# A change to a kernel

A Trainium2 kernel in raw Bass. Each change is traced through the code before it is run; then its result is given, and at the end why.

## The inputs

From the reference program:

~~~python
kernel_name = 'mk_audio_tower_d1_tok_audfeat512_r4_d92cd5'
~~~

The reference program's inputs, by name, type and shape:

~~~text
x: float32 [16, 750, 128]
L0_tok_W1: float32 [128, 512]
L0_tok_b1: float32 [512]
L0_tok_W2: float32 [512, 512]
L0_tok_b2: float32 [512]
L0_tok_W3: float32 [512, 1]
L0_tok_b3: float32 [1]
L0_attn_gamma: float32 [128]
L0_attn_beta: float32 [128]
L0_attn_wq1: float32 [512, 128]
L0_attn_wqd: float32 [512, 3]
L0_attn_wk1: float32 [512, 128]
L0_attn_wkd: float32 [512, 3]
L0_attn_wv1: float32 [512, 128]
L0_attn_wvd: float32 [512, 3]
L0_attn_wout: float32 [128, 512]
L0_ffn_gate_w: float32 [128, 16]
L0_ffn_w1: float32 [16, 128, 512]
L0_ffn_b1: float32 [16, 512]
L0_ffn_w2: float32 [16, 512, 128]
L0_ffn_b2: float32 [16, 128]
L0_ffn_sw1: float32 [128, 512]
L0_ffn_sb1: float32 [512]
L0_ffn_sw2: float32 [512, 128]
L0_ffn_sb2: float32 [128]
~~~

## The kernel

This version passes the check below. Parts that the changes do not touch are left out, as marked.

~~~python
import concourse.bass as bass
from concourse import mybir
from contextlib import ExitStack
F32 = mybir.dt.float32
F32R = mybir.dt.float32r
I32 = mybir.dt.int32
U32 = mybir.dt.uint32
BF16 = mybir.dt.bfloat16
ALU = mybir.AluOpType
ACT = mybir.ActivationFunctionType
AX_X = mybir.AxisListType.X
B, T, C = 16, 750, 128
N = T // 2
PT_ = 125
TT_, NT = T // PT_, N // PT_
D = 512
DC = D // 128
HEADS, DH = 8, 64
E = 16
TOK = B * N
CAP = TOK // E
NE = N + 1
ROW = C + E
GE = E // 2
TEMP, EPS = 1e-5, 1e-5
MASKED = 3.4028234663852886e38
BITS = 30
def slopes(heads):
    return [2.0 ** (-8.0 * (h + 1) / heads) for h in range(heads)]
def wait(eng, sem, value):
    if isinstance(value, int) and value <= 0:
        return
    eng.wait_ge(sem, value)
def wait_apart(eng, sem, value, passed):
    wait(eng, sem, value)
    if not isinstance(value, int):
        eng.sem_inc(passed, 1)
# ... lines 38 to 41 left out
def build(nc, x, tW1, tb1, tW2, tb2, tW3, tb3, gamma, beta, wq1, wqd, wk1, wkd, wv1, wvd, wout,
          gate_w, ew1, eb1, ew2, eb2, sw1, sb1, sw2, sb2, out):
    ctx = ExitStack()
    with ctx:
        ctx.enter_context(nc.allow_non_contiguous_dma(reason="short vectors, once"))
        def sb(name, shape, dt=F32):
            return ctx.enter_context(nc.sbuf_tensor(name, shape, dt))
        mid = ctx.enter_context(ExitStack())
        def sbm(name, shape, dt=F32):
            return mid.enter_context(nc.sbuf_tensor(name, shape, dt))
        def sem(name):
# ... lines 53 to 58 stand in the diff
        gammac = sb("gammac", [128, 1])
        betac = sb("betac", [128, 1])
        sb1c = sb("sb1c", [128, DC])
        mhalf = sb("mhalf", [PT_, NT])
        probsT = sb("probsT", [128, 2, N])
        thr = sb("thr", [128, 2], I32)
        cnt = sb("cnt", [128, 4])
        tries = sb("tries", [128, BITS // 2, 3], I32)
        same = sb("same", [128, 128])
        before = sb("before", [128, 128])
        tTall = sb("tTall", [128, TOK])
        Hall = sb("Hall", [PT_, B, NT, C])
# ... lines 71 to 88 left out
        HB = 1
# ... lines 90 to 116 left out
        s_xtp = sem("s_xnT_in_psum")
        s_xn = sem("s_xnT_ready")
# ... lines 119 to 125 stand in the diff
        wraw = tTall[:, at[1]:at[2]].rearrange("p (n m d) -> p n m d", n=3, m=DC)
        woraw = tTall[:, at[2]:at[3]]
        zrow = tTall[:B, 2 * DC * D:2 * DC * D + T]
        cs = tTall[:B, 2 * DC * D + T:2 * DC * D + 2 * T + 1]
        out_rows = out.rearrange("b n c -> (b n) c")
        def z_rows(first, end):
            return z_dram[2 * first:2 * end].rearrange("(b u) n -> b (u n)", u=2)
        def cumulate(dve, n, s_sig, s_zsum, upto):
            if upto == 1:
                dve.wait_ge(s_sig, 1)
                nc.vector.tensor_scalar(zrow[:n], zrow[:n], TEMP, None, ALU.add).then_inc(s_zsum, 1)
# ... lines 137 to 140 left out
            else:
# ... lines 142 to 145 left out
                nc.vector.tensor_tensor_scan(cs[:n, 1:T + 1], one_col[:n].broadcast_to([n, T]), zrow[:n], 0.0, ALU.mult,
                                             ALU.add).then_inc(s_zsum, 1)
# ... lines 148 to 186 left out
        def take_pooled(dve, m, ps):
            dve.wait_ge(s_ein, m + 1)
            wait(dve, s_lnp, 4 * m)
            nc.vector.tensor_copy(Hall[:, m], ps[:PT_, :NT * C].rearrange("p (t c) -> p t c", c=C)).then_inc(s_lnd, 1)
        def pooled_stats(dve, m):
            dve.wait_ge(s_lnd, LN * m + 1)
            for t in range(NT):
                nc.vector.bn_stats(lnstat[:, t], Hall[:, m, t]).then_inc(s_lnd, 1)
# ... lines 195 to 197 left out
        def normalise(pool, m):
            pool.wait_ge(s_lnd, LN * (m + 1))
            nc.gpsimd.tensor_scalar(lnve[:], lnmv[:, :, 1], 1.0 + EPS, EPS * EPS, ALU.mult, ALU.add).then_inc(s_lnp, 1)
# ... lines 201 to 206 left out
            nc.gpsimd.tensor_tensor(n2[:], n2[:], lnr[:, :, None].broadcast_to([PT_, NT, C]),
                                    ALU.mult).then_inc(s_lnp, 1)
# ... lines 209 to 213 left out
        def take_n2T(act, m, ps):
            act.wait_ge(s_xtp, m + 1)
            wait(act, s_xn, m)
            nc.scalar.activation(xnT[:], ps[:, :N], ACT.Identity, bias=betac[:, 0:1],
                                 scale=gammac[:, 0:1]).then_inc(s_xh, 1)
            nc.scalar.activation(xnThl[:, m % 2, 0, 2:XPAD], ps[:, :N], ACT.Identity,
                                 bias=betac[:, 0:1], scale=gammac[:, 0:1]).then_inc(s_xh, 1)
# ... lines 221 to 224 left out
        with ExitStack() as one:
            def sb_(name, shape, dt=F32):
                return one.enter_context(nc.sbuf_tensor(name, shape, dt))
            def sem(name):
                return one.enter_context(nc.semaphore(name))
# ... lines 230 to 284 left out
            def _(sp):
# ... lines 286 to 290 left out
                sp.dma_start(b3c[:], tb3.rearrange("(o n) -> o n", o=1).broadcast_to([B, 1])).then_inc(s_w, 16)
# ... lines 292 to 329 left out
            def _(pool):
# ... lines 331 to 367 left out
            def _(pe):
# ... lines 369 to 457 left out
            def _(act):
# ... lines 459 to 506 left out
            def _(dve):
                def split_x(g, p):
                    dve.wait_ge(s_xp, g + 1)
                    wait(dve, s_h1, 4 * g - 4)
                    nc.vector.tensor_copy(xThl[:, p, 0, :N], bank[p][:, :N]).then_inc(s_xt, 1)
# ... lines 512 to 542 left out
                def weigh(g, s, i):
                    p = s % 2
                    for c in range(DC):
                        dve.wait_ge(s_g2, 4 * g + c + 1)
                        if c == 0:
                            wait(dve, s_z, i)
                            nc.vector.tensor_scalar(zacc[:, s], h2[:, p, 0], w3c[:, 0:1], None,
                                                    ALU.mult).then_inc(s_za, 1)
                        else:
                            dve.wait_ge(s_za, 4 * g + c)
                            nc.vector.scalar_tensor_tensor(out=zacc[:, s], in0=h2[:, p, c], scalar=w3c[:, c:c + 1],
                                                           in1=zacc[:, s], op0=ALU.mult, op1=ALU.add).then_inc(s_za, 1)
                def copy_z(i):
                    dve.wait_ge(s_z, i + 1)
                    wait(dve, s_zs, 16 * i)
                    nc.vector.tensor_copy(zsb[:], bank[6][:, :N]).then_inc(s_zc, 1)
                for g in range(2 * B):
# ... lines 560 to 573 left out
                    if g == 3:
                        dve.wait_ge(s_sm, 1)
                        nc.vector.tensor_scalar(diff[:], diff[:], GE - 1, None, ALU.bitwise_and).then_inc(s_sm, 1)
# ... lines 577 to 616 left out
        with ExitStack() as two:
            def sb_(name, shape, dt=F32):
                return two.enter_context(nc.sbuf_tensor(name, shape, dt))
            def sem(name):
                return two.enter_context(nc.semaphore(name))
# ... lines 622 to 683 left out
            s_tts = sem("s_tT_stored")
            s_ps = sem("s_probsT_stored")
# ... lines 686 to 692 stand in the diff
            s_sig = sem("s_other_sigmoid_ready")
            s_zsum = sem("s_other_z_steps")
# ... lines 695 to 707 left out
            def _(sp):
                def body(b, u):
# ... lines 710 to 714 left out
                    if valid(m):
# ... lines 716 to 719 left out
                        for half in range(2):
                            sp.dma_start(probsT[m * GE:(m + 1) * GE, half], pTs[half * GE:(half + 1) * GE]
                                         ).then_inc(s_ps, 16)
                    m = b - 1
                    if valid(m):
                        sp.wait_ge(s_tt, m + 1)
                        sp.dma_start(tTall[:, bass.ds(m * N, N)], tT[:]).then_inc(s_tts, 16)
                sp.dma_start(z_dram[2 * B - 4:2 * B], zsb[0:128:32]).then_inc(s_zt, 16)
# ... lines 728 to 736 stand in the diff
                sp.wait_ge(s_tts, 16 * B)
            def pair_before(b, c, back):
# ... lines 739 to 742 left out
            def _(pe):
# ... lines 744 to 815 left out
                def transpose_tokens(src, done):
                    for t in range(NT):
                        last = nc.tensor.transpose(G2[:, t * PT_:(t + 1) * PT_], src[:, t, 0:C], ident[:PT_, :PT_])
                    last.then_inc(done, 1)
                def shared_h(j, q):
                    if (j, q) == (0, 0):
                        pe.wait_ge(s_v, 4 * B)
                        pe.wait_ge(s_vt, 4 * B)
                        pe.wait_ge(s_tts, 16 * HB)
# ... lines 825 to 909 left out
            def _(act):
# ... lines 911 to 925 left out
                def gelu_shared(j):
                    for m in range(DC):
                        act.wait_ge(s_sh, 4 * j + m + 1)
                        if (j, m) == (0, 0):
                            act.wait_ge(s_sp, 8 * B)
                        nc.scalar.activation(QK[:, j, m], (G0, G1)[m % 2][:, :N], ACT.Gelu_apprx_tanh,
                                             bias=sb1c[:, m:m + 1]).then_inc(s_shr, 1)
                def first_tap(m, c, q):
# ... lines 934 to 936 left out
                    nc.scalar.activation(tap0[:, q], (G0, G1)[q][:, 0:N], ACT.Copy,
                                         scale=qkd[:, q, c, 0:1]).then_inc(s_t0, 1)
                def body(b, u):
                    for h in range(HEADS):
# ... lines 941 to 956 left out
                        if part == 1 and valid(k):
                            act.wait_ge(s_vp, 4 * k + e + 1)
                            wait(act, s_vt1, 4 * k + e)
                            nc.scalar.activation(tap0[:, 2], G1[:, 0:N], ACT.Copy,
                                                 scale=vd[:, e, 0:1]).then_inc(s_vt0, 1)
# ... lines 962 to 992 left out
            def _(pool):
                nc.gpsimd.memset(P[:, :, 2 * N:PW], 0.0).then_inc(s_pad, 1)
                def rsqrt(ve, r, mv, grow_, eps, s, n):
                    nc.gpsimd.tensor_scalar(ve[:], mv[:, :, 1], grow_, eps, ALU.mult, ALU.add).then_inc(s, 1)
                    pool.wait_ge(s, n + 1)
                    nc.gpsimd.tensor_tensor(r[:], ve[:], mhalf[:], ALU.pow).then_inc(s, 1)
                def ln_apply(dst, m, mv, r, s, n):
# ... lines 1000 to 1002 left out
                    nc.gpsimd.tensor_tensor(dst[:, :, 0:C], dst[:, :, 0:C],
                                            r[:, :, None].broadcast_to([PT_, NT, C]), ALU.mult).then_inc(s, 1)
                def body(b, u):
                    for h in range(HEADS):
# ... lines 1007 to 1010 left out
                        if h == 5 and valid(b - 1):
# ... lines 1012 to 1018 left out
                            nc.gpsimd.tensor_tensor(Hall[:, m], Hall[:, m], sb2b[:, None, :].broadcast_to(
                                [PT_, NT, C]), ALU.add).then_inc(s_hb, 1)
                bodies(pool, body)
            @block.vector
            def _(dve):
# ... lines 1024 to 1040 left out
                def body(b, u):
                    for h in range(HEADS):
                        c, part = h // 2, h % 2
                        m, d = pair_before(b, c, 2)
                        if part == 1 and valid(m):
# ... lines 1046 to 1048 left out
                            nc.vector.tensor_tensor(OT[:, d].rearrange("p (t i) -> p t i", i=PT_),
                                                    bO[:, :N].rearrange("p (t i) -> p t i", i=PT_),
                                                    PT[:, d % 2, 1:4, N:TW], ALU.mult).then_inc(s_o, 1)
# ... lines 1052 to 1074 left out
                        if part == 0 and valid(m):
                            for q in range(2):
# ... lines 1077 to 1079 left out
                                nc.vector.scalar_tensor_tensor(out=tap1[:, q], in0=ps[:, 1:N + 1],
                                                               scalar=qkd[:, q, d, 1:2], in1=tap0[:, q],
                                                               op0=ALU.mult, op1=ALU.add).then_inc(s_t1, 1)
                                dve.wait_ge(s_t1, n + 1)
                                wait(dve, s_sp, 8 * (m - 1) + 2 * d + 2)
                                nc.vector.scalar_tensor_tensor(out=QK[:, q, d], in0=ps[:, 2:N + 2],
                                                               scalar=qkd[:, q, d, 2:3], in1=tap1[:, q],
                                                               op0=ALU.mult, op1=ALU.add).then_inc(s_qk, 1)
                        if h == 0 and valid(b - 2):
# ... lines 1089 to 1094 left out
                            nc.vector.tensor_tensor(row[:, :, C:ROW], lg[:],
                                                    lrec[:, :, None].broadcast_to([PT_, NT, E]),
                                                    ALU.mult).then_inc(s_lf, 1)
                        if (b, h) == (B + 1, 3):
                            j = 0
# ... lines 1100 to 1106 stand in the diff
                            cell_overlap(dve, b + 3, h - 2)
                        if (b, h) == (0, 1):
# ... lines 1109 to 1118 left out
                        if h == 2 and valid(b - 2):
# ... lines 1120 to 1122 left out
                            nc.vector.tensor_copy(pTs[:], G2[:E, :N]).then_inc(s_pc, 1)
                        if h == 1 and weights_ahead(b + 3):
                            take_cs(dve, b + 3)
                        if h == 3 and valid(b - 1):
# ... lines 1127 to 1129 left out
                            nc.vector.tensor_tensor(Hall[:, m], Hall[:, m],
                                                    G2[:PT_, :NT * C].rearrange("p (t c) -> p t c", c=C),
                                                    ALU.add).then_inc(s_g, 1)
# ... lines 1133 to 1136 left out
                        if h == 7 and valid(b - 1):
                            m = b - 1
                            dve.wait_ge(s_lp, m + 1)
                            nc.vector.reduce_max(lmax[:], G2[:PT_, :NT * E].rearrange("p (t e) -> p t e", e=E),
                                                 AX_X).then_inc(s_lm, 1)
                            dve.wait_ge(s_lm, 2 * m + 1)
                            nc.vector.tensor_tensor(lg[:], G2[:PT_, :NT * E].rearrange("p (t e) -> p t e", e=E),
                                                    lmax[:, :, None].broadcast_to([PT_, NT, E]),
                                                    ALU.subtract).then_inc(s_lm, 1)
                bodies(dve, body)
        mid.close()
# ... lines 1148 to 1154 stand in the diff
            def sem(name):
                return three.enter_context(nc.semaphore(name))
            STEPS = BITS // 2
# ... lines 1158 to 1161 left out
            COLS = NT * B * GE
            ROUND = 1.5 * 2.0 ** 23
            RING = GE
            COUNTS, TOTALS, SELECTED = 3 * STEPS, STEPS, 9
            THRESHOLD = 4 * STEPS - 1
# ... lines 1167 to 1169 left out
            PASSED = NT + 1
            NB = B - HB
# ... lines 1172 to 1180 stand in the diff
            grow = sb_("grow", [128, 1], I32)
            over = sb_("over", [128, N])
# ... lines 1183 to 1187 left out
            ones_r = sb_("ones_r", [128, N])
# ... lines 1189 to 1198 left out
            listT = sb_("listT", [SLOT, AW, GE])
# ... lines 1200 to 1203 left out
            tile_of = sb_("tile_of", [128, GE])
            idx = sb_("idx", [PT_, 2, NT, GE], U32)
            tok = sb_("tok", [PT_, RING, NT, ROW])
# ... lines 1207 to 1222 stand in the diff
            s_sel = sem("s_selection_steps")
            s_m = sem("s_selection_matmuls")
            s_hot = sem("s_onehot_steps")
            s_end = sem("s_passed_tiles_steps")
            s_idx = sem("s_lists_ready")
            s_ew = [sem(f"s_expert_weights{u}") for u in range(2)]
            s_ga = [sem(f"s_tokens_gathered{r}") for r in range(RING)]
            s_tp = sem("s_tokT_in_psum")
# ... lines 1231 to 1236 stand in the diff
            block = three.enter_context(nc.Block())
            def load_expert(eng, e, u):
# ... lines 1239 to 1255 stand in the diff
                nc.gpsimd.memset(ones_r[:], 1.0).then_inc(s_c, 1)
                nc.gpsimd.iota(pidx[:], pattern=[[0, 1]], base=0, channel_multiplier=1,
                               allow_small_or_imprecise_dtypes=True).then_inc(s_c, 1)
                nc.gpsimd.memset(hotA[:, :, NA:], 0.0).then_inc(s_c, 1)
                nc.gpsimd.iota(slots[:], pattern=[[1, N]], base=0, channel_multiplier=0,
                               allow_small_or_imprecise_dtypes=True).then_inc(s_c, 1)
                nc.gpsimd.iota(diagi[:], pattern=[[-1, GE]], base=GE, channel_multiplier=1).then_inc(s_c, 1)
                nc.gpsimd.memset(spread[:], 0.0).then_inc(s_c, 1)
                pool.wait_ge(s_c, 6)
# ... lines 1265 to 1270 stand in the diff
                        out=tok[:, e % RING, k], out_offset=None, in_=table,
                        in_offset=bass.IndirectOffsetOnAxis(ap=idx[:, e // GE, k, e % GE:e % GE + 1], axis=0)
# ... lines 1273 to 1293 stand in the diff
                for r in range(RING):
                    pool.wait_ge(s_ga[r], 2 * 16 * NT)
            @block.tensor
            def _(pe):
                def shared(n):
                    turn, q = n // 4, n % 4
                    if q < 2 and turn < NB:
                        b = turn
                        for m in (2 * q, 2 * q + 1):
                            wait(pe, s_hr, 4 * b + m - 1)
                            nc.tensor.matmul(H_B[m % 2][:, :N], SW1[:, m * 128:(m + 1) * 128],
                                             tTall[:, (HB + b) * N:(HB + b + 1) * N], start=True,
                                             stop=True).then_inc(s_h, 1)
                    if q >= 2 and turn > 0:
# ... lines 1308 to 1317 stand in the diff
                            last.then_inc(s_y, 1)
                def shared_units(first, end):
                    for n in range(first, end):
                        shared(n)
# ... lines 1322 to 1334 left out
                def collect(half):
                    hotA2 = hotA[:].rearrange("p c a e -> p (c a e)")
                    pe.wait_ge(s_hot, LISTED * half + HOT)
                    pe.wait_ge(s_c, 3)
# ... lines 1339 to 1343 left out
                def transpose_lists(half):
                    pe.wait_ge(s_hot, LISTED * half + HOT + 2)
                    nc.tensor.transpose(SMALL_B[:SLOT, LT:LT + 128], lists[:], ident[:]).then_inc(s_m, 1)
                def make_indices(half):
                    pe.wait_ge(s_hot, LISTED * half + HOT + 3)
                    pe.wait_ge(s_c, 7)
# ... lines 1350 to 1360 left out
                def transpose_tokens(e):
                    r = e % RING
                    pe.wait_ge(s_ga[r], 16 * NT * (e // RING + 1))
                    wait(pe, s_tc, e)
                    for k in range(NT):
                        last = nc.tensor.transpose(TOK_B[:, k * PT_:(k + 1) * PT_], tok[:, r, k, 0:C],
                                                   ident[:PT_, :PT_])
                    last.then_inc(s_tp, 1)
                def first_layer(e):
# ... lines 1370 to 1375 stand in the diff
                                         start=True, stop=True).then_inc(s_eh, 1)
# ... lines 1377 to 1392 stand in the diff
                        nc.tensor.matmul(SMALL_B[:, TOT:TOT + 3], same[:], cnt[:, 0:3], start=True,
# ... lines 1394 to 1408 stand in the diff
                        transpose_tokens(e + 1)
                    second_layer(e)
                shared_units(0, FIRST_UNITS)
                search(0, FIRST_UNITS)
                done = STEP_UNITS[0][-1]
                place_totals(0)
                shared_units(done, LIST_UNITS[0])
                transpose_chosen(0)
                shared_units(LIST_UNITS[0], LIST_UNITS[1])
                collect(0)
                transpose_lists(0)
# ... lines 1420 to 1443 stand in the diff
                        if m == 0:
# ... lines 1445 to 1456 stand in the diff
                    for k, flags in enumerate((over, tied, ties)):
                        nc.vector.tensor_scalar(flags[:], probsT[:, half], bits[:, k:k + 1].bitcast(F32), 0.0,
                                                ALU.is_ge, ALU.add, accum_out=cnt[:, k:k + 1]).then_inc(s_n, 1)
# ... lines 1460 to 1466 stand in the diff
                def decide(half, n, added):
                    base, limit = THRESHOLD * half, thr[:, half:half + 1]
                    dve.wait_ge(s_tot, TOTALS * half + n + 1)
                    nc.vector.tensor_scalar(reached[:], SMALL_B[:, TOT:TOT + 3], float(CAP),
                                            float(1 << (BITS - 2 - 2 * n)), ALU.is_ge, ALU.mult).then_inc(s_thr, 1)
                    dve.wait_ge(s_thr, base + 4 * n + 1)
                    with nc.allow_low_precision(reason="a sum of three equal powers of two or zeros, exact"):
                        nc.vector.reduce_sum(grow[:], reached[:], AX_X).then_inc(s_thr, 1)
                    dve.wait_ge(s_thr, base + 4 * n + 2)
                    if n < STEPS - 1:
                        nc.vector.scalar_tensor_tensor(out=cand[:], in0=tries[:, n + 1], scalar=limit,
                                                       in1=grow[:, 0:1].broadcast_to([128, 3]), op0=ALU.bitwise_or,
                                                       op1=ALU.bitwise_or).then_inc(s_thr, 1)
                        dve.wait_ge(s_thr, base + 4 * n + 3)
                        count(half, cand)
                        if n > 0:
# ... lines 1483 to 1493 stand in the diff
                def select(half, added, upto):
                    base, m, limit = SELECTED * half, LIST_MM * half, thr[:, half:half + 1].bitcast(F32)
                    nc.vector.tensor_scalar(over[:], probsT[:, half], limit, 0.0, ALU.is_gt, ALU.add,
                                            accum_out=cnt[:, 1:2]).then_inc(s_sel, 1)
                    nc.vector.tensor_scalar(tied[:], probsT[:, half], limit, 0.0, ALU.is_equal, ALU.add,
                                            accum_out=cnt[:, 2:3]).then_inc(s_sel, 1)
                    dve.wait_ge(s_sel, base + 2)
                    dve.wait_ge(s_c, 1)
                    nc.vector.tensor_tensor_scan(ties[:], ones_r[:], tied[:], 0.0, ALU.mult,
                                                 ALU.add).then_inc(s_sel, 1)
                    add_shared(added, upto)
                    dve.wait_ge(s_m, m + 1)
                    nc.vector.tensor_scalar(room[:, 0:1], SMALL_B[:, 2:3], -1.0, float(CAP), ALU.mult,
                                            ALU.add).then_inc(s_sel, 1)
                    dve.wait_ge(s_sel, base + 4)
                    nc.vector.tensor_tensor(room[:, 1:2], room[:, 0:1], SMALL_B[:, 3:4],
                                            ALU.subtract).then_inc(s_sel, 1)
                    dve.wait_ge(s_sel, base + 5)
                    nc.vector.scalar_tensor_tensor(out=ties[:], in0=ties[:], scalar=room[:, 1:2], in1=tied[:],
                                                   op0=ALU.is_le, op1=ALU.mult).then_inc(s_sel, 1)
                    dve.wait_ge(s_sel, base + 6)
                    nc.vector.tensor_tensor(chosen[:], over[:], ties[:], ALU.add).then_inc(s_sel, 1)
                    dve.wait_ge(s_sel, base + 7)
                    nc.vector.tensor_tensor_scan(place[:], ones_r[:], chosen[:], 0.0, ALU.mult,
                                                 ALU.add).then_inc(s_sel, 1)
                    dve.wait_ge(s_sel, base + 8)
                    dve.wait_ge(s_m, m + 2)
                    nc.vector.scalar_tensor_tensor(out=chosen[:], in0=place[:], scalar=SMALL_B[:, 4:5], in1=chosen[:],
                                                   op0=ALU.add, op1=ALU.mult).then_inc(s_sel, 1)
                    nc.vector.tensor_scalar(ends[:], place[:, PT_ - 1::PT_], SMALL_B[:, 4:5], None,
                                            ALU.add).then_inc(s_end, 1)
                def split_places(half):
                    base = LISTED * half
                    dve.wait_ge(s_m, LIST_MM * half + 3)
                    dve.wait_ge(s_c, 2)
                    nc.vector.tensor_scalar(quot[:], CHOSEN_B[:PT_, :COLS], 1.0 / SLOT, -(1.0 + SLOT // 2) / SLOT,
                                            ALU.mult, ALU.add).then_inc(s_hot, 1)
                    dve.wait_ge(s_hot, base + 1)
                    nc.vector.tensor_scalar(fa[:], quot[:], ROUND, -ROUND, ALU.add, ALU.add).then_inc(s_hot, 1)
                    dve.wait_ge(s_hot, base + 2)
                    nc.vector.scalar_tensor_tensor(out=fb[:], in0=fa[:], scalar=-float(SLOT), in1=CHOSEN_B[:PT_, :COLS],
                                                   op0=ALU.mult, op1=ALU.add).then_inc(s_hot, 1)
                def hot_a(half):
                    for a in range(NA):
                        nc.vector.tensor_scalar(hotA[:, :, a], fa[:].rearrange("p (c e) -> p c e", e=GE), float(a),
                                                pidx[:, 0:1], ALU.is_equal, ALU.mult).then_inc(s_hot, 1)
# ... lines 1540 to 1543 left out
                def pass_tiles(half):
                    for j in range(NT):
# ... lines 1546 to 1549 left out
                        else:
                            nc.vector.scalar_tensor_tensor(out=passed[:], in0=slots[:], scalar=ends[:, j:j + 1],
                                                           in1=passed[:], op0=ALU.is_ge, op1=ALU.add).then_inc(s_end, 1)
                def pick(half, between=()):
                    base = LISTED * half + HOT
                    dve.wait_ge(s_i, 3)
                    dve.wait_ge(s_m, LIST_MM * half + 4)
                    nc.vector.tensor_tensor(picked[:], LIST_B[:, :SLOT * GE].rearrange("p (b e) -> p b e", e=GE),
                                            diag[:, None, :].broadcast_to([128, SLOT, GE]),
                                            ALU.mult).then_inc(s_hot, 1)
                    dve.wait_ge(s_hot, base + 1)
                    nc.vector.reduce_sum(lists[:], picked[:], AX_X).then_inc(s_hot, 1)
                    for e in between:
                        weigh(e)
                    dve.wait_ge(s_m, LIST_MM * half + 5)
                    nc.vector.tensor_copy(listT[:].rearrange("b a e -> b (a e)"), SMALL_B[:SLOT, LT:LT + 128]
                                          ).then_inc(s_hot, 1)
                    dve.wait_ge(s_m, LIST_MM * half + 6)
                    nc.vector.tensor_copy(idx[:, half], CHOSEN_B[:PT_, IX:IX + NT * GE].rearrange(
                        "p (k e) -> p k e", e=GE)).then_inc(s_idx, 1)
                def take_tokens(e):
                    dve.wait_ge(s_tp, e + 1)
# ... lines 1572 to 1581 stand in the diff
                    added = decide(0, n, added)
                ready = summed(STEP_UNITS[0][-1])
# ... lines 1584 to 1589 stand in the diff
                nc.vector.tensor_scalar(tile_of[:], same[:, 0:GE], float(PT_), None, ALU.mult).then_inc(s_i, 1)
                dve.wait_ge(s_i, 1)
# ... lines 1592 to 1614 stand in the diff
_INS = ['x', 'L0_tok_W1', 'L0_tok_b1', 'L0_tok_W2', 'L0_tok_b2', 'L0_tok_W3', 'L0_tok_b3', 'L0_attn_gamma',
        'L0_attn_beta', 'L0_attn_wq1', 'L0_attn_wqd', 'L0_attn_wk1', 'L0_attn_wkd', 'L0_attn_wv1', 'L0_attn_wvd',
        'L0_attn_wout', 'L0_ffn_gate_w', 'L0_ffn_w1', 'L0_ffn_b1', 'L0_ffn_w2', 'L0_ffn_b2', 'L0_ffn_sw1',
        'L0_ffn_sb1', 'L0_ffn_sw2', 'L0_ffn_sb2']
_OUTS = [((B, N, C), 'float32')]
# ... lines 1620 to 1637 left out
~~~

## The check

Each version is built for the chip and then run in the instruction-level simulator with its race detector on. The run must end, and the outputs must be finite and agree with the reference within bounds. A version can fail by a data race, a semaphore race, a deadlock, NaN or inf, wrong values, a read of memory that it has not written, or a refusal by the build. The simulator fills memory that was never written with NaN and refuses most reads of bytes that still belong to an earlier tile.

## Change 1, to the kernel above

~~~diff
--- before.py
+++ after.py
@@ -53,6 +53,8 @@
             return ctx.enter_context(nc.semaphore(name))
         z_dram = nc.dram_tensor("z_scratch", (2 * B, N), F32, kind="Internal").ap()
         table = nc.dram_tensor("token_table", (TOK, ROW), F32, kind="Internal").ap()
+        routed = nc.dram_tensor("routed", (TOK, C), F32, kind="Internal").ap()
+        routed_b = routed.rearrange("(b n) c -> b n c", n=N)
         table_b = table.rearrange("(b n) c -> b n c", n=N)
         bank = [ctx.enter_context(nc.psum_tensor(f"bank{i}", [128, 512], F32)) for i in range(8)]
         ident = sb("ident", [128, 128])
@@ -119,7 +121,6 @@
         s_xh = sem("s_xnT_steps")
         s_pad = sem("s_xnT_padded")
         s_zs = sem("s_z_stored")
-        s_first = sem("s_first_outputs_stored")
         PASSES = ((0, 0), (0, 1), (1, 0))
         at = [0, DC * D, DC * D + 3 * D, DC * D + 4 * D]
         W2 = tTall[:, at[0]:at[1]].rearrange("p (k n) -> p k n", n=D)
@@ -686,7 +687,6 @@
             s_sh = sem("s_first_shared_h_in_psum")
             s_shr = sem("s_first_shared_h_ready")
             s_sy = sem("s_first_shared_y_in_psum")
-            s_sr = sem("s_first_shared_sum_ready")
             s_on = [sem(f"s_waits_passed{n}") for n in range(2)]
             s_zt = sem("s_last_z_stored")
             s_zl = sem("s_other_z_loaded")
@@ -728,9 +728,6 @@
                 sp.wait_ge(s_zt, 16)
                 sp.dma_start(zrow[:B - HEAD], z_rows(HEAD, B)).then_inc(s_zl, 16)
                 bodies(sp, body)
-                for j in range(HB):
-                    sp.wait_ge(s_sr, j + 1)
-                    sp.dma_start(out[j].rearrange("(t p) c -> p t c", p=PT_), Hall[:, j]).then_inc(s_first, 16)
                 sp.wait_ge(s_zl, 16)
                 sp.wait_ge(s_tab, 16 * B)
                 sp.wait_ge(s_ps, 32 * B)
@@ -1100,7 +1097,7 @@
                             dve.wait_ge(s_sy, j + 1)
                             dve.wait_ge(s_hb, j + 1)
                             nc.vector.tensor_tensor(Hall[:, j], Hall[:, j], bS[j][:PT_, :NT * C].rearrange(
-                                "p (t c) -> p t c", c=C), ALU.add).then_inc(s_sr, 1)
+                                "p (t c) -> p t c", c=C), ALU.add)
                         if h == 1 and ahead(b + 1):
                             split_n2T(dve, b + 1)
                         if h >= 2 and weights_ahead(b + 3):
@@ -1148,7 +1145,7 @@
         EW1 = sb("EW1", [128, 2, D])
         EW2 = sb("EW2", [128, 2, DC, C])
         EB1 = sb("EB1", [128, 2, DC])
-        EB2 = sb("EB2", [1, 2, C])
+        EB2 = sb("EB2", [PT_, 2, C])
         with ExitStack() as three:
             def sb_(name, shape, dt=F32):
                 return three.enter_context(nc.sbuf_tensor(name, shape, dt))
@@ -1172,9 +1169,12 @@
             UNITS = 4 * (NB + 1)
             FIRST_UNITS = 2
             STEP_UNITS = ([FIRST_UNITS + 2 * (k + 1) for k in range(STEPS)],
-                          [41 + 2 * (k + 1) for k in range(STEPS)])
+                          [43, 45, 46, 46, 46, 48, 48, 48, 50, 50, 50, 52, 52, 52, 54])
             LIST_UNITS = (33, 39, 41)
-            LATE_GATHERS = dict(zip(range(4, 13), (3, 3, 3, 3, 3, 3, 2, 2, 2)))
+            AHEAD = 3
+            GATHERS = (3, 3, 3, 3, 3, 0, 2, 16, 2, 2, 2)
+            H_SHARED = (12, 12, 13, 13, 14)
+            WIDE = 120
             hS = sb_("hS", [128, 2, DC, N])
             reached = sb_("reached", [128, 3])
             cand = sb_("cand", [128, 3], I32)
@@ -1207,16 +1207,24 @@
             tokT = sb_("tokT", [128, 2, N])
             hE = sb_("hE", [128, 2, DC, N])
             yE = sb_("yE", [PT_, 2, NT, C])
+            EB2s = sb_("EB2s", [PT_, 2, NT, C])
+            zeros = sb_("zeros", [PT_, NT, C])
+            sums = sb_("sums", [PT_, B, NT, C])
             CHOSEN_B, LIST_B, SMALL_B = bank[0], bank[3], bank[5]
             TOT, LT, IX = 8, 16, COLS
-            H_B, Y_B, TOK_B = (bank[6], bank[7]), (bank[2], bank[4]), bank[1]
+            H_B, SY_B, EY_B, TOK_B = (bank[6], bank[7]), bank[2], bank[4], bank[1]
+            SUM_B = (bank[0], bank[3])
             s_c = sem("s_pool_consts2")
             s_i = sem("s_dve_consts2")
             s_h = sem("s_shared_h_in_psum")
             s_hr = sem("s_shared_h_ready")
             s_y = sem("s_shared_y_in_psum")
             s_yr = sem("s_shared_sum_ready")
-            s_out = sem("s_shared_stored")
+            s_zero = sem("s_routed_rows_zeroed")
+            s_rl = sem("s_first_half_sums_loaded")
+            s_rp = sem("s_first_half_sums_in_psum")
+            s_fin = sem("s_output_so_far_ready")
+            s_out = sem("s_output_so_far_stored")
             s_n = sem("s_count_ready")
             s_tot = sem("s_total_in_psum")
             s_thr = sem("s_threshold_steps")
@@ -1231,6 +1239,7 @@
             s_tc = sem("s_tokT_ready")
             s_eh = sem("s_expert_h_in_psum")
             s_ehr = sem("s_expert_h_ready")
+            s_eb = sem("s_expert_bias_weighed")
             s_ey = sem("s_expert_y_in_psum")
             s_ys = sem("s_expert_y_scored")
             s_sc = sem("s_scattered")
@@ -1239,17 +1248,32 @@
                 eng.dma_start(EW1[:, u], ew1[e]).then_inc(s_ew[u], 16)
                 eng.dma_start(EW2[:, u], ew2[e].rearrange("(k p) n -> p k n", p=128)).then_inc(s_ew[u], 16)
                 eng.dma_start(EB1[:, u], eb1[e].rearrange("(m p) -> p m", p=128)).then_inc(s_ew[u], 16)
-                eng.dma_start(EB2[:, u], eb2[e].rearrange("(o n) -> o n", o=1)).then_inc(s_ew[u], 16)
+                eng.dma_start(EB2[:, u], eb2[e].rearrange("(o n) -> o n", o=1).broadcast_to([PT_, C])
+                              ).then_inc(s_ew[u], 16)
             @block.sync
             def _(sp):
                 for e in range(2):
                     load_expert(sp, e, e)
-                for b in range(NB):
-                    sp.wait_ge(s_yr, b + 1)
-                    sp.dma_start(out[HB + b].rearrange("(t p) c -> p t c", p=PT_), Hall[:, HB + b]
-                                 ).then_inc(s_out, 16)
-                for e in range(2, E):
-                    sp.wait_ge(s_ey, 2 * (e - 1))
+                sp.wait_ge(s_c, 8)
+                for b in range(B):
+                    sp.dma_start(routed_b[b].rearrange("(t p) c -> p t c", p=PT_), zeros[:]).then_inc(s_zero, 16)
+                for e in range(2, GE + 2):
+                    sp.wait_ge(s_ey, e - 1)
+                    sp.wait_ge(s_eb, e - 1)
+                    load_expert(sp, e, e % 2)
+                sp.wait_ge(s_sc, 16 * NT * GE)
+                for b in range(B):
+                    rows = routed_b[b].rearrange("(t p) c -> p t c", p=PT_)
+                    sp.dma_start(sums[:WIDE, b], rows[:WIDE]).then_inc(s_rl, 16)
+                    sp.dma_start(sums[WIDE:, b], rows[WIDE:]).then_inc(s_rl, 16)
+                for b in range(B):
+                    rows = out[b].rearrange("(t p) c -> p t c", p=PT_)
+                    sp.wait_ge(s_fin, b + 1)
+                    sp.dma_start(rows[:WIDE], Hall[:WIDE, b]).then_inc(s_out, 16)
+                    sp.dma_start(rows[WIDE:], Hall[WIDE:, b]).then_inc(s_out, 16)
+                for e in range(GE + 2, E):
+                    sp.wait_ge(s_ey, e - 1)
+                    sp.wait_ge(s_eb, e - 1)
                     load_expert(sp, e, e % 2)
             @block.gpsimd
             def _(pool):
@@ -1265,6 +1289,7 @@
                 nc.gpsimd.affine_select(out=spread[:], in_=spread[:], compare_op=ALU.not_equal, fill=1.0,
                                         base=PT_ - SLOT, pattern=[[-1, 2 * PT_ - SLOT]],
                                         channel_multiplier=1).then_inc(s_c, 1)
+                nc.gpsimd.memset(zeros[:], 0.0).then_inc(s_c, 1)
                 def gather(e, k):
                     pool.wait_ge(s_idx, e // GE + 1)
                     nc.gpsimd.indirect_dma_start(
@@ -1273,21 +1298,22 @@
                         ).then_inc(s_ga[e % RING], 16)
                 def scatter(e):
                     wait(pool, s_sc, 16 * NT * e)
+                    pool.wait_ge(s_ys, NT * (e + 1))
                     for k in range(NT):
-                        pool.wait_ge(s_ys, NT * e + k + 1)
                         nc.gpsimd.indirect_dma_start(
-                            out=out_rows, out_offset=bass.IndirectOffsetOnAxis(
+                            out=routed if e < GE else out_rows, out_offset=bass.IndirectOffsetOnAxis(
                                 ap=idx[:, e // GE, k, e % GE:e % GE + 1], axis=0),
                             in_=yE[:, e % 2, k], in_offset=None, compute_op=ALU.add,
                             bounds_check=TOK - 1, oob_is_err=True).then_inc(s_sc, 16)
-                for n in range(NT * GE):
+                for n in range(NT * AHEAD):
                     gather(n // NT, n % NT)
-                pool.wait_ge(s_first, 16 * HB)
-                pool.wait_ge(s_out, 16 * NB)
-                n = NT * GE
+                n = NT * AHEAD
+                pool.wait_ge(s_zero, 16 * B)
                 for e in range(E):
+                    if e == GE:
+                        pool.wait_ge(s_out, 32 * B)
                     scatter(e)
-                    for _ in range(LATE_GATHERS.get(e, 0)):
+                    for _ in range(GATHERS[e] if e < len(GATHERS) else 0):
                         gather(n // NT, n % NT)
                         n += 1
                 pool.wait_ge(s_sc, 16 * NT * E)
@@ -1308,10 +1334,10 @@
                         b = turn - 1
                         if q == 2:
                             pe.wait_ge(s_hr, 4 * b + 4)
-                            wait(pe, s_yr, b - 1)
+                            wait(pe, s_yr, b)
                         for i in range(6 * (q - 2), 6 * (q - 1)):
                             t, k = i // DC, i % DC
-                            last = nc.tensor.matmul(Y_B[b % 2][:PT_, t * C:(t + 1) * C],
+                            last = nc.tensor.matmul(SY_B[:PT_, t * C:(t + 1) * C],
                                                     hS[:, b % 2, k, t * PT_:(t + 1) * PT_], SW2[:, k],
                                                     start=(k == 0), stop=(k == DC - 1))
                         if q == 3:
@@ -1370,6 +1396,7 @@
                     u = e % 2
                     pe.wait_ge(s_ew[u], 16 * 4 * (e // 2 + 1))
                     pe.wait_ge(s_tc, e + 1)
+                    pe.wait_ge(s_hr, 4 * (H_SHARED[e] if e < len(H_SHARED) else NB))
                     for m in range(DC):
                         wait(pe, s_ehr, 4 * e + m - 1)
                         nc.tensor.matmul(H_B[m % 2][:, :N], EW1[:, u, m * 128:(m + 1) * 128], tokT[:, u],
@@ -1377,16 +1404,20 @@
                 def second_layer(e):
                     u = e % 2
                     pe.wait_ge(s_ehr, 4 * e + 4)
+                    wait(pe, s_ys, NT * e)
                     for t in range(NT):
-                        y = Y_B[min(t, 1)][:PT_, t * C:(t + 1) * C]
-                        if t < 2:
-                            wait(pe, s_ys, NT * (e - 1) + 1 if t == 0 else NT * e)
                         for k in range(DC):
-                            nc.tensor.matmul(y, hE[:, u, k, t * PT_:(t + 1) * PT_], EW2[:, u, k], start=(k == 0),
-                                             stop=False)
-                        last = nc.tensor.matmul(y, ones_r[0:1, 0:PT_], EB2[0:1, u], start=False, stop=True)
-                        if t != 1:
-                            last.then_inc(s_ey, 1)
+                            last = nc.tensor.matmul(EY_B[:PT_, t * C:(t + 1) * C],
+                                                    hE[:, u, k, t * PT_:(t + 1) * PT_], EW2[:, u, k],
+                                                    start=(k == 0), stop=(k == DC - 1))
+                    last.then_inc(s_ey, 1)
+                def bring_sums(first, end):
+                    for b in range(first, end):
+                        pe.wait_ge(s_rl, 32 * (b + 1))
+                        wait(pe, s_fin, b - 1)
+                        nc.tensor.matmul(SUM_B[b % 2][:PT_, :NT * C], ident[:PT_, :PT_],
+                                         sums[:, b].rearrange("p t c -> p (t c)"), start=True,
+                                         stop=True).then_inc(s_rp, 1)
                 def search(half, done):
                     for k in range(STEPS):
                         pe.wait_ge(s_n, COUNTS * half + 3 * k + 3)
@@ -1394,15 +1425,13 @@
                                          stop=True).then_inc(s_tot, 1)
                         shared_units(done, min(STEP_UNITS[half][k], UNITS))
                         done = min(STEP_UNITS[half][k], UNITS)
-                        if half and k == STEPS - 3:
+                        if half and k == 2:
                             transpose_tokens(0)
-                            first_layer(0)
-                        if half and k == STEPS - 2:
-                            transpose_tokens(1)
-                            pe.wait_ge(s_yr, NB)
-                            second_layer(0)
-                        if half and k == STEPS - 1:
-                            first_layer(1)
+                        if half and k >= 3 and k % 3 == 0:
+                            first_layer(k // 3 - 1)
+                        if half and k >= 3 and k % 3 == 1:
+                            transpose_tokens(k // 3)
+                            second_layer(k // 3 - 1)
                 def expert(e):
                     first_layer(e)
                     if e + 1 < E:
@@ -1420,24 +1449,41 @@
                 make_indices(0)
                 shared_units(LIST_UNITS[1], LIST_UNITS[2])
                 search(1, LIST_UNITS[2])
+                done = STEP_UNITS[1][-1]
                 place_totals(1)
-                transpose_tokens(2)
-                second_layer(1)
+                shared_units(done, done + 2)
                 transpose_chosen(1)
-                first_layer(2)
-                transpose_tokens(3)
-                second_layer(2)
-                first_layer(3)
+                first_layer(4)
+                transpose_tokens(5)
+                second_layer(4)
+                shared_units(done + 2, done + 4)
+                first_layer(5)
                 collect(1)
-                second_layer(3)
+                second_layer(5)
                 transpose_lists(1)
                 make_indices(1)
-                transpose_tokens(4)
-                for e in range(4, E):
+                transpose_tokens(6)
+                shared_units(done + 4, done + 6)
+                first_layer(6)
+                transpose_tokens(7)
+                second_layer(6)
+                shared_units(done + 6, UNITS)
+                first_layer(7)
+                second_layer(7)
+                pe.wait_ge(s_idx, 2)
+                bring_sums(0, 2)
+                transpose_tokens(8)
+                bring_sums(2, 6)
+                first_layer(8)
+                bring_sums(6, 10)
+                second_layer(8)
+                bring_sums(10, B)
+                transpose_tokens(9)
+                for e in range(9, E):
                     expert(e)
             @block.scalar
             def _(act):
-                for b in range(NB):
+                def gelu_shared(b):
                     u = b % 2
                     for m in range(DC):
                         act.wait_ge(s_h, 4 * b + m + 1)
@@ -1445,12 +1491,24 @@
                             wait(act, s_y, b - 1)
                         nc.scalar.activation(hS[:, u, m], H_B[m % 2][:, :N], ACT.Gelu_apprx_tanh,
                                              bias=sb1c[:, m:m + 1]).then_inc(s_hr, 1)
-                for e in range(E):
+                def gelu_expert(e):
                     u = e % 2
                     for m in range(DC):
                         act.wait_ge(s_eh, 4 * e + m + 1)
                         nc.scalar.activation(hE[:, u, m], H_B[m % 2][:, :N], ACT.Gelu_apprx_tanh,
                                              bias=EB1[:, u, m:m + 1]).then_inc(s_ehr, 1)
+                    wait(act, s_ys, NT * (e - 1))
+                    for k in range(NT):
+                        last = nc.scalar.activation(EB2s[:, u, k], EB2[:, u], ACT.Copy,
+                                                    scale=tok[:, e % RING, k, C + e:C + e + 1])
+                    last.then_inc(s_eb, 1)
+                gelu_first = 0
+                for e in range(E):
+                    before_e = H_SHARED[e] if e < len(H_SHARED) else NB
+                    for b in range(gelu_first, before_e):
+                        gelu_shared(b)
+                    gelu_first = before_e
+                    gelu_expert(e)
             @block.vector
             def _(dve):
                 def count(half, bits):
@@ -1460,7 +1518,7 @@
                 def add_shared(first, end):
                     for b in range(first, end):
                         dve.wait_ge(s_y, b + 1)
-                        nc.vector.tensor_tensor(Hall[:, HB + b], Y_B[b % 2][:PT_, :NT * C].rearrange(
+                        nc.vector.tensor_tensor(Hall[:, HB + b], SY_B[:PT_, :NT * C].rearrange(
                             "p (t c) -> p t c", c=C), Hall[:, HB + b], ALU.add).then_inc(s_yr, 1)
                 def summed(units):
                     return min(max(0, (units - 4) // 4), NB)
@@ -1483,11 +1541,11 @@
                             ready = summed(STEP_UNITS[half][n - 1])
                             add_shared(added, ready)
                             added = max(added, ready)
-                        if half and n == STEPS - 3:
+                        if half and n == 2:
                             take_tokens(0)
-                        if half and n == STEPS - 2:
-                            take_tokens(1)
-                            weigh(0)
+                        if half and n >= 3 and n % 3 == 1:
+                            take_tokens(n // 3)
+                            weigh(n // 3 - 1)
                     nc.vector.tensor_tensor(limit, limit, grow[:], ALU.bitwise_or).then_inc(s_thr, 1)
                     dve.wait_ge(s_thr, base + (4 * n + 4 if n < STEPS - 1 else 4 * n + 3))
                     return added
@@ -1572,10 +1630,18 @@
                     nc.vector.tensor_copy(tokT[:, e % 2], TOK_B[:, :N]).then_inc(s_tc, 1)
                 def weigh(e):
                     wait(dve, s_sc, 16 * NT * (e - 1))
+                    dve.wait_ge(s_ey, e + 1)
+                    dve.wait_ge(s_eb, e + 1)
                     for k in range(NT):
-                        dve.wait_ge(s_ey, 2 * e + min(k, 1) + 1)
-                        nc.vector.tensor_scalar(yE[:, e % 2, k], Y_B[min(k, 1)][:PT_, k * C:(k + 1) * C],
-                                                tok[:, e % RING, k, C + e:C + e + 1], None, ALU.mult).then_inc(s_ys, 1)
+                        nc.vector.scalar_tensor_tensor(out=yE[:, e % 2, k], in0=EY_B[:PT_, k * C:(k + 1) * C],
+                                                       scalar=tok[:, e % RING, k, C + e:C + e + 1],
+                                                       in1=EB2s[:, e % 2, k], op0=ALU.mult,
+                                                       op1=ALU.add).then_inc(s_ys, 1)
+                def finish_sums(first, end):
+                    for b in range(first, end):
+                        dve.wait_ge(s_rp, b + 1)
+                        nc.vector.tensor_tensor(Hall[:, b], SUM_B[b % 2][:PT_, :NT * C].rearrange(
+                            "p (t c) -> p t c", c=C), Hall[:, b], ALU.add).then_inc(s_fin, 1)
                 added = 0
                 count(0, tries[:, 0])
                 for n in range(STEPS):
@@ -1584,6 +1650,8 @@
                 select(0, added, ready)
                 split_places(0)
                 hot_a(0)
+                added = summed(LIST_UNITS[1] - 3)
+                add_shared(ready, added)
                 hot_b(0, SLOT)
                 dve.wait_ge(s_c, 5)
                 nc.vector.tensor_scalar(diagi[:], diagi[:], GE - 1, None, ALU.bitwise_and).then_inc(s_i, 1)
@@ -1592,23 +1660,34 @@
                 nc.vector.tensor_scalar(diag[:], diagi[:], 0.0, None, ALU.is_equal).then_inc(s_i, 1)
                 pass_tiles(0)
                 count(1, tries[:, 0])
-                added = summed(LIST_UNITS[1])
-                add_shared(ready, added)
                 pick(0)
+                ready = summed(LIST_UNITS[2])
+                add_shared(added, ready)
+                added = ready
                 for n in range(STEPS):
                     added = decide(1, n, added)
-                select(1, added, NB)
-                take_tokens(2)
-                weigh(1)
+                select(1, added, added)
                 split_places(1)
                 hot_a(1)
-                take_tokens(3)
+                take_tokens(5)
+                add_shared(added, added + 1)
                 hot_b(0, SLOT)
-                weigh(2)
+                weigh(4)
                 pass_tiles(1)
-                pick(1, between=(3,))
-                take_tokens(4)
-                for e in range(4, E):
+                pick(1, between=(5,))
+                take_tokens(6)
+                add_shared(added + 1, added + 2)
+                take_tokens(7)
+                weigh(6)
+                add_shared(added + 2, NB)
+                weigh(7)
+                finish_sums(0, 2)
+                take_tokens(8)
+                finish_sums(2, 10)
+                weigh(8)
+                finish_sums(10, B)
+                take_tokens(9)
+                for e in range(9, E):
                     if e + 1 < E:
                         take_tokens(e + 1)
                     weigh(e)
~~~

### Trace

1. The diff, in order.
- DRAM `routed` and `routed_b` are added. `s_first` and `s_sr` go, together with SP's early store of `Hall[:, j]`.
- `EB2` becomes `[PT_, 2, C]`.
- `STEP_UNITS[1]`, `AHEAD`, `GATHERS`, `H_SHARED` and `WIDE` are set.
- `EB2s`, `zeros` and `sums` are new. Bank 2 becomes `SY_B`, bank 4 `EY_B`, and banks 0 and 3 `SUM_B`.
- New semaphores are `s_zero`, `s_rl`, `s_rp`, `s_fin` and `s_eb`.
- SP zeroes `routed`, later loads it into `sums` and stores `out`. Pool scatters experts 0..7 to `routed` and 8..15 to `out`.
- PE, ACT and DVE are reordered. The bias moves from a matmul to ACT plus DVE.

2. Constants: NB = 15, UNITS = 64, GE = RING = 8, NT = 3, STEPS = 15. New SBUF per partition is `sums` 16·3·128·4 = 24576 B, `EB2s` 3072 B and `zeros` 1536 B, 29184 B in all. `EB2` keeps 1024 B per partition. Too many allocations are left out to form a total.

3. Can the single `SY_B` stop PE? Output b begins at unit 4b+6 with `wait(pe, s_yr, b)`.
- Half 0: unit 30 (b=6) falls in step 14, and DVE at n=13 adds up to summed(28) = 6, enough. `select` adds b=6 and the code after `hot_a(0)` adds b=7 (summed(36) = 8), so unit 38 (b=8) proceeds before `collect(0)`. After `pick(0)`, summed(41) = 9.
- Half 1: unit 42 needs 9, present. Unit 46 at k=5 needs 10, and n=2 adds to summed(45) = 10. Unit 50 at k=11 needs 11, and n=6 adds to summed(48) = 11. n=12 reaches 12, so unit 54 proceeds.
- Later, `add_shared(12,13)`, `(13,14)` and `(14,15)` stand ahead of units 58 and 62 and after unit 63. No cycle is found there.

4. Does ACT's order match PE's use of `H_B`? ACT runs shared 0..11, experts 0 and 1, shared 12, experts 2 and 3, shared 13, expert 4, shared 14, then the other experts.
- PE emits shared 11 at units 44 and 45, by k=2, and `first_layer(0)` follows at k=3 after `s_hr` 48. Shared 12 (units 48, 49, k=8) follows `second_layer(1)`, whose `s_ehr` 8 proves both banks free.
- Shared 13 (k=14) follows `second_layer(3)`. Shared 14 (units 56, 57) follows `second_layer(4)`. `first_layer(4)` waits for 56, which shared 13 gives; later experts wait for 60. The banks are safe and the orders agree.

5. DVE tokens: `take_tokens(0)` comes at n=2; n = 4, 7, 10, 13 take 1..4 and weigh 0..3. PE does the matching transposes at the same k.
- Afterwards, `take_tokens(5)` meets `transpose_tokens(5)`. `hot_b` precedes PE's `collect(1)`, and `weigh(5)` inside `pick` follows `second_layer(5)`, which PE issues right after `collect(1)`.
- Experts 6 and 7 interleave the same way, with no circular wait.

6. Gathers: 9 in front, then 15 after scatters 0..4, giving 24 = experts 0..7. Then 2+16+2+2+2 = 24 more, so 48 in all. Expert 8 overwrites `tok` slot 0 after `scatter(6)`, long after `weigh(0)`. ACT's read of `tok` for `EB2s` reaches Pool through `s_eb`, `weigh` and `s_ys`. The ring holds.

7. New bias path: `EB2s` has its reuse wait `wait(act, s_ys, NT * (e - 1))`. `s_eb` rises on the last of three ACT copies; the Trainium skill's ScalarE pages make that queue strict FIFO, so the last stands for all three. ACT reads `EB2` and `tok` after `s_eh`, which PE raises after `s_ew` and `s_tc`. Reloading `EB2` waits for `s_eb` e−1. `scalar_tensor_tensor` has one PSUM tensor and one SBUF tensor, which is legal.

8. DRAM ordering: `zeros` is written by the eighth `s_c` increment, which SP awaits. `scatter(0)` follows the full `s_zero` total of 256. SP reads `routed` after `s_sc` 16·3·8 = 384, all that is issued by then, since `scatter(8)` needs `s_out` 512. The `out` stores are covered by that full total. In each of these the wait asks for every increment outstanding.

9. Removed `s_sr`: `Hall[:, 0]` is added in block two and read by DVE in block three. The other `Hall` rows, written by Pool, cross the same block end and are read with only an `s_y` wait. `SUM_B` takes banks 0 and 3 after `s_idx` 2, which follows DVE's last reads of `CHOSEN_B` and `LIST_B`.

10. Tail: SP's loads come after `load_expert` 9, which needs only `s_ey` 8 and `s_eb` 8. `bring_sums` waits `s_fin` b−1, and DVE runs `finish_sums(0,2)`, take 8, `(2,10)`, weigh 8, `(10,16)` in PE's order. No deadlock appears.

11. What does `s_rl` prove? SP runs `for b in range(B)` with two `dma_start(sums[...], ...).then_inc(s_rl, 16)` per trip and no wait between trips. All 32 DMAs can be in flight, with a final value of 512. PE asks for an intermediate value: `pe.wait_ge(s_rl, 32 * (b + 1))`.
- Take b=0, threshold 32. With the likely split, 120 partitions run on 15 engines and 5 partitions on 5, so each wide DMA posts 1 at once and each narrow one 11. Three issued pairs alone can give 36 before any data lands.
- So increments of trips 1 and 2 can meet the wait meant for trip 0. In a middle trip, b=7 asks for 256 while trips 8..15 may be contributing. Only b=15 (512) is exact.

12. Does SP's single queue give order? The Trainium skill's DMA page says completion is not FIFO per issuing engine, and warns of this case: two DMAs in flight sharing one semaphore let a wait pass before the earlier one has landed. Is there another wait covering it? `bring_sums` has only `s_rl` and `s_fin` b−1; the latter concerns `SUM_B` and does not restrain SP. The matmul then reads `sums[:, b]` with nothing else showing it landed.

13. Printed neighbours avoid this: `s_ga` is per ring slot, `s_ew` per buffer, `s_zero` and `s_out` are awaited in full. `s_rl` is the exception. Unordered reads of `sums` would be a consequence of the same fault, but the ambiguous wait is the root.

14. Weighing: schedules, banks, ring and scatter ordering close. The open place is `s_rl`, certain as an ambiguous wait on any schedule, since 32 unordered DMAs feed one counter with 15 intermediate thresholds. A semaphore race is expected as the first failure. The remaining chance of passing rests on a simulator that treats one queue's completions as ordered.

Verdict before the run: it fails with a semaphore race (chance of passing: 22 in 100).

### Result

The version failed with a semaphore race.

~~~text
SemaphoreRace: PE (I-16626) waits for semaphore $200 s_first_half_sums_loaded >= 32, which can be met by SP (I-15346) (incremented it to 16), SP (I-15347) (incremented it to 32) and also by SP (I-15350) (incremented it to 80), SP (I-15351) (incremented it to 96): on hardware the wait may pass after either.
~~~

## Trying a fix

Step 11 found this fault: the PE wait on `s_first_half_sums_loaded >= 32` is `bring_sums` at b=0, met by trip 0 (16, 32) or also by trip 2 (80, 96). Awaiting all 32 loads, as `s_zero` and `s_out` are awaited, needs no new semaphore.

~~~diff
--- before.py
+++ after.py
@@ -1414,5 +1414,5 @@
                 def bring_sums(first, end):
                     for b in range(first, end):
-                        pe.wait_ge(s_rl, 32 * (b + 1))
+                        pe.wait_ge(s_rl, 32 * B)
                         wait(pe, s_fin, b - 1)
                         nc.tensor.matmul(SUM_B[b % 2][:PT_, :NT * C], ident[:PT_, :PT_],
~~~

The threshold becomes 512, the sum of all increments of `s_rl`, so no uncounted one exists, and every load has landed before a matmul reads `sums`. The loads wait only for `s_sc` 384, which `weigh(7)` enables before `finish_sums`, so no cycle arises. No space or semaphore is added. The risk is a second fault hidden so far in the tail, such as the unsignalled `Hall[:, j]` addition crossing the block end. Chance of passing: 85 in 100.

The patched version passed the check.

The pass confirms that `32 * B` = 512 closes the race. The patch cures the fault but adds more order than needed: no sum reaches PSUM while a later row still loads. One semaphore per `b` would keep that overlap. "The loads wait only for `s_sc` 384" is false: SP first passes waits on `s_c`, `s_ey` and `s_eb`. The patched version was not run on a chip.

## Why change 1 failed

The deciding rule is the one that step 12 takes from the Trainium skill's DMA page: a partial count on a semaphore that several DMAs in flight share names no DMA where the increments not counted are ordered neither after the wait nor after the increments that it counts. The increments of trips 1 to 15 are ordered neither after the wait for 32 nor after the increments of trip 0, so they can meet that wait. Before the change there was no `sums` and no such load, so the fault is new with these lines. A chip would be exposed too: the matmul could read `sums[:, b]` before it landed, and the page reports stale data on trn2 from this pattern. For this kernel that is not run.

The trace in hindsight. The verdict before the run was right, and steps 11 and 12 decided it. The recount of 120 partitions on 15 engines, 5 on 5, and 3 · (1 + 11) = 36 holds, as do 256 for b=7, 29184 B, 48 gathers and the unit schedule. One attribution is wrong: step 7 credits the strict FIFO of the ScalarE queue to the ScalarE pages, while the statement stands on the skill's PSUM and TensorE pages. The step's conclusion stands.

Step 11's engine split was marked as likely; the message confirms the ambiguous wait, not that split. Step 2 left the space total unformed because allocations are left out. The patched version, with only the `s_rl` threshold changed, settles the doubts in steps 3 to 10 for the simulator: build, order of PE, ACT and DVE, ring and scatters. The trace named no second fault, and the run showed none.

To carry over. When a change loads several buffers by DMA without waits between them and a consumer takes them one at a time, check that each wait counts every increment of its semaphore, except those ordered after the wait or after the increments that it counts. A semaphore for each buffer, or one awaited in full for all buffers, gives this. Without that order, a threshold partway up a shared counter does not show which DMA landed, even when one queue issues them all.
